# A change to a kernel

A Trainium2 kernel in raw Bass. Each change is traced through the code before it is run; then its result is given, and at the end why.

## The inputs

The reference program's inputs, by name, type and shape:

~~~text
L0_attn_h_t: float32 [1, 2048, 128]
L0_attn_W_DQ: float32 [128, 32]
L0_attn_b_DQ: float32 [32]
L0_attn_W_UQ: float32 [32, 1024]
L0_attn_b_UQ: float32 [1024]
L0_attn_W_DKV: float32 [128, 32]
L0_attn_b_DKV: float32 [32]
L0_attn_W_UK: float32 [32, 1024]
L0_attn_b_UK: float32 [1024]
L0_attn_W_UV: float32 [32, 1024]
L0_attn_b_UV: float32 [1024]
L0_attn_W_QR: float32 [32, 256]
L0_attn_b_QR: float32 [256]
L0_attn_W_KR: float32 [128, 32]
L0_attn_b_KR: float32 [32]
L0_attn_W_O: float32 [1024, 128]
L0_attn_b_O: float32 [128]
L0_ffn_gate_w: float32 [8, 128]
L0_ffn_down_w: float32 [8, 64, 128]
L0_ffn_down_b: float32 [8, 64]
L0_ffn_up_w: float32 [8, 128, 64]
L0_ffn_up_b: float32 [8, 128]
L1_attn_W_emb: float32 [2048, 128]
L1_attn_W_anchor: float32 [64, 64]
L1_attn_W_out: float32 [128, 1024]
L1_attn_b_out: float32 [128]
L1_ffn_w_gate: float32 [128, 8]
L1_ffn_w_g: float32 [8, 128, 176]
L1_ffn_w_u: float32 [8, 128, 176]
L1_ffn_w_d: float32 [8, 176, 128]
~~~

## The kernel

This version passes the check below. Parts that the changes do not touch are left out, as marked.

~~~python
from contextlib import ExitStack
import concourse.bass as bass
from concourse import mybir
ALU = mybir.AluOpType
ACT = mybir.ActivationFunctionType
AX = mybir.AxisListType
F32 = mybir.dt.float32
F32R = mybir.dt.float32r
U32 = mybir.dt.uint32
P = 128
BLK = 512
TPB = BLK // P
EPS = 1e-5
def build_kernel(nc, d, out):
    S, D = d["L0_attn_h_t"].shape[1:]
    NT = S // P
    NB = S // BLK
    C = d["L0_attn_W_DQ"].shape[1]
    H = d["L0_attn_W_QR"].shape[1] // C
    DK = d["L0_attn_W_UQ"].shape[1] // H
# ... lines 21 to 23 left out
    assert D == P and DK == P and NT == 16 and H == 8 and C == 32
    ctx = ExitStack()
    with ctx:
# ... lines 27 to 81 left out
        uq = sb("uq", [C1, H * DK])
        uk = sb("uk", [C1, H * DK])
        uv = sb("uv", [C1, H * DK])
        w_o = sb("w_o", [P, H, D])
        b_o = sb("b_o", [1, D])
        uqT = sb("uqT", [P, H, P])
        ukT = sb("ukT", [P, H, P])
        ukb = sb("ukb", [P, H])
        uvT = sb("uvT", [P, H, C1])
        qr_at = sb("qr_at", [P, H, P])
# ... lines 92 to 97 left out
        w_a_lo = sb("w_a_lo", [P, H1 * A], F32R)
        w_oT = sb("w_oT", [P, HP, D])
        w_v = sb("w_v", [P, H1, D])
        gate0T = sb("gate0T", [P, E])
        gate1_hi = sb("gate1_hi", [P, E], F32R)
        gate1_lo = sb("gate1_lo", [P, E], F32R)
        up_x = sb("up_x", [P, E // 2, D])
        hsum = sb("hsum", [P, NB + 1])
        sel = sb("sel", [P, E // 2, 2, BN])
        sel_dT = sb("sel_dT", [P, P])
        sel_uT = sb("sel_uT", [P, D])
        sel_b = sb("sel_b", [P, 1])
        top_w = sb("top_w", [P, 1])
        pooled = sb("pooled", [P, 1])
        hid0 = sb("hid0", [P, 2, BLK])
        bias0 = sb("bias0", [P, D])
        gb = sb("gb", [E, P])
        g8 = sb("g8", [1, 7, E])
        gi = sb("gi", [1, E], U32)
        g1 = sb("g1", [1, 8])
        nrm2 = sb("nrm2", [P, H1, A])
        attn = ctx.enter_context(ExitStack())
        def sb(name, shape, dt=F32, stack=attn):
            return stack.enter_context(nc.sbuf_tensor(name, shape, dt))
        SH, ONE0, ONE1 = 3 * C, 3 * C + 1, 3 * C + 3
        KBUF = 3
        rest = sb("rest", [P, 467])
        wa_hi = sb("wa_hi", [P, H, P], F32R)
        wa_lo = sb("wa_lo", [P, H, P], F32R)
        kcol = sb("kcol", [P, H])
        kcol_m = sb("kcol_m", [P, H])
        unit = sb("unit", [P, 8])
        kk = sb("kk", [P, S], F32R)
        key = sb("key", [P, KBUF, S], F32R)
        q_rows = sb("q_rows", [P, NB, BLK], F32R)
        q_cols = sb("q_cols", [P, NB, BLK], F32R)
        val = sb("val", [P, NT, C])
        proj = sb("proj", [P, H, D])
        ones_v = sb("ones_v", [P, C])
        mean_v = sb("mean_v", [P, 1])
        nmx = sb("nmx", [P, 2, TPB], F32R)
        E_SH, E_ONE, M_KEY, M_CQ, M_KK, B_CQ, B_CQM = range(7)
        ld_x = [sem(f"ld_x{b}") for b in range(NB)]
        ld_k, ld_p, ld_u, ld_q, ld_w = sem("ld_k"), sem("ld_p"), sem("ld_u"), sem("ld_q"), sem("ld_w")
        N_LD_K, N_LD_P, N_LD_U, N_LD_Q, N_LD_W = 3, 7, 4, 4, 5
        N_ONES, N_CONST = 16, 18
        s_const, s_zero, s_unit = sem("s_const"), sem("s_zero"), sem("s_unit")
        s_st, s_mv, s_ve, s_rstd, s_hn = sem("s_st"), sem("s_mv"), sem("s_ve"), sem("s_rstd"), sem("s_hn")
        s_hT_ps, s_hT = sem("s_hT_ps"), sem("s_hT")
        s_wT_ps, s_wT, s_place = sem("s_wT_ps"), sem("s_wT"), sem("s_place")
        s_a_ps, s_wah, s_wal, s_kb_ps, s_kb = sem("s_a_ps"), sem("s_wah"), sem("s_wal"), sem("s_kb_ps"), sem("s_kb")
        s_bkm = sem("s_bkm")
        s_kk_ps, s_cq_ps, s_val_ps = sem("s_kk_ps"), sem("s_cq_ps"), sem("s_val_ps")
        s_kkh, s_cqh, s_kk, s_cq, s_val, s_qcol = (sem(n) for n in ("s_kkh", "s_cqh", "s_kk", "s_cq", "s_val", "s_qcol"))
        s_g_ps, s_g, s_b_ps, s_gb, s_gbias = sem("s_g_ps"), sem("s_g"), sem("s_b_ps"), sem("s_gb"), sem("s_gbias")
        RING = NT
        CPB = NT // 2
        NBLK = H * NB
        NCHUNK = NBLK * CPB
# ... lines 157 to 163 stand in the diff
        prob = sb("prob", [P, RING, BLK])
        part = sb("part", [P, 2, NG, BLK])
        pair = sb("pair", [P, 2, BLK])
        den_sb = sb("den_sb", [P, BLK])
        den = sb("den", [P, 2, TPB])
        mx = sb("mx", [P, 2, TPB, 4])
        u_sb = sb("u_sb", [P, 2, BLK])
        rden = sb("rden", [P, 2, TPB])
        s_aside = sem("s_aside")
        s_kps, s_kh, s_key = sem("s_kps"), sem("s_kh"), sem("s_key")
        s_mps, s_mrd, s_sel = sem("s_mps"), sem("s_mrd"), sem("s_nmx")
        s_shift = sem("s_shift")
        s_sc, s_exp, s_pv, s_sum = sem("s_sc"), sem("s_exp"), sem("s_pv"), sem("s_sum")
        s_late, s_pair = sem("s_late"), sem("s_pair")
        def begun(n):
            return 4 if n == 0 else 5 * n + 4
        def paired(n):
            return 5 * n + 7
        s_join = sem("s_join")
        s_usb, s_ops, s_rden, s_acc = sem("s_usb"), sem("s_ops"), sem("s_rden"), sem("s_acc")
        s_ones, s_densb, s_dend = sem("s_ones"), sem("s_densb"), sem("s_dend")
        s_den_ps, DEN_PS0 = s_place, 1
        SUMS_AT, OUT_AT = 1, 6
        BANK, BEFORE, holds = {}, {}, {}
        def place_item(item, bank):
            BANK[item], BEFORE[item], holds[bank] = bank, holds.get(bank), item
        turn = 0
        for x in range(2 * LEAD):
            place_item(("rows", x), 3 + x % 4)
# ... lines 193 to 203 stand in the diff
                    todo.append(("sums", n - 2))
                if slot == OUT_AT and 2 <= n < NBLK - 1:
                    todo.append(("out", n - 2))
            for item in todo:
                place_item(item, 3 + turn % 4)
                turn += 1
        for item, bank in ((("sums", NBLK - 3), 4), (("out", NBLK - 3), 6), (("sums", NBLK - 2), 5), (("norm", 0), 3),
                           (("out", NBLK - 2), 5), (("sums", NBLK - 1), 6), (("norm", 1), 4), (("out", NBLK - 1), 5)):
            place_item(item, bank)
        attn.close()
        late = ctx.enter_context(ExitStack())
        def sb(name, shape, dt=F32):
            return late.enter_context(nc.sbuf_tensor(name, shape, dt))
        hT_hi = sb("hT_hi", [P, S], F32R)
        hT_lo = sb("hT_lo", [P, S], F32R)
        w_hi = [sb(f"w_hi{n}", [P, E * M1], F32R) for n in range(3)]
        with ExitStack() as over:
            w_lo = [over.enter_context(nc.sbuf_tensor(f"w_lo{n}", [P, E * M1], F32R)) for n in range(3)]
        w_raw = [sb(f"w_raw{n}", [P, E * M1]) for n in range(3)]
        cen = emb[:, :, :].rearrange("p (b t) d -> p b (t d)", b=2).rearrange("p b (h a) -> p b h a", a=A)
        prb_hT = hT[:, :, :].rearrange("p (b x) n -> p b (x n)", b=2).rearrange("p b (h a) -> p b h a", a=A)
        prb = [prb_hT[:, 0], prb_hT[:, 1], prb2[:, :, :]]
        nrm = [sb("nrm0", [P, H1, A]), hid0[:, :, :].rearrange("p x n -> p (x n)").rearrange("p (h a) -> p h a", a=A), nrm2]
        phalf = [t.rearrange("p (h a) -> p h a", a=A // 2)
                 for t in (sel[:, :, :, :].rearrange("p j k c -> p (j k c)"), up_x[:, :, :].rearrange("p j n -> p (j n)"))]
        tmax = sb("tmax", [P, 2, H1])
        tsum = sb("tsum", [P, 2, H1])
        trec = sb("trec", [P, 2, H1])
        yT, zz = w_out, w_oT
        asum = sb("asum", [P, 4, HP])
        apart = sb("apart", [P, HP, NT])
        top1 = sb("top1", [P, TPB, E])
        idx1 = sb("idx1", [P, TPB, E], U32)
        idf1 = sb("idf1", [P, 2, TPB, E])
        pd = sb("pd", [P, 2, 4, TPB])
        eq = sb("eq", [P, 4, TPB, E])
        gw = sb("gw", [P, NB, TPB, E])
        def layernorm(tag, wait_x, whole, by_scalar=NB, signals=None, first=0):
            names = ("st", "mv", "ve", "rstd", "hn", "ps", "hT", "lo") + (("nmr", "hns") if by_scalar < NB else ())
            s = signals or {n: sem(f"s_{tag}_{n}") for n in names}
            def normed(eng, b):
                if b < by_scalar:
                    eng.wait_ge(s["hn"], TPB * (first + b + 1))
                else:
                    eng.wait_ge(s["hns"], TPB * (b - by_scalar + 1))
            def on_vector_stats(dve, b):
                wait_x(dve, b)
                for i in range(TPB):
                    dve.bn_stats(stats[:, b % 2, i, :], X[:, TPB * b + i, :]).then_inc(s["st"], 1)
                if b >= 2:
                    dve.wait_ge(s["rstd"], first + b - 1)
                    if b - 2 >= by_scalar:
                        dve.wait_ge(s["nmr"], 2 * (b - 2 - by_scalar) + 1)
                for i in range(TPB):
                    dve.wait_ge(s["st"], TPB * (first + b) + i + 1)
                    dve.bn_aggr(mv[:, b % 2, i, :], stats[:, b % 2, i, :]).then_inc(s["mv"], 1)
            def on_gpsimd(pool, b):
                pool.wait_ge(s["mv"], TPB * (first + b + 1))
                if b >= 2:
                    normed(pool, b - 2)
                pool.tensor_scalar(vare[:, b % 2, :], mv[:, b % 2, :, 1], EPS, None, ALU.add).then_inc(s["ve"], 1)
                pool.wait_ge(s["ve"], first + b + 1)
                pool.tensor_tensor(rstd[:, b % 2, :], vare[:, b % 2, :], mhalf[:, :], ALU.pow).then_inc(s["rstd"], 1)
                if b >= by_scalar:
                    pool.tensor_scalar(nmr[:, b % 2, :], mv[:, b % 2, :, 0], -1.0, None, ALU.mult).then_inc(s["nmr"], 1)
                    pool.wait_ge(s["nmr"], 2 * (b - by_scalar) + 1)
                    pool.wait_ge(s["rstd"], first + b + 1)
                    pool.tensor_tensor(nmr[:, b % 2, :], nmr[:, b % 2, :], rstd[:, b % 2, :], ALU.mult).then_inc(s["nmr"], 1)
            def norm(eng, b):
                if b >= by_scalar:
                    eng.wait_ge(s["nmr"], 2 * (b - by_scalar + 1))
                else:
                    eng.wait_ge(s["rstd"], first + b + 1)
# ... lines 277 to 289 left out
            def on_scalar(act, b, bank):
                act.wait_ge(s["ps"], first + b + 1)
# ... lines 292 to 295 left out
            def on_vector_lo(dve, b, bank):
                cols = slice(b * BLK, (b + 1) * BLK)
                dve.wait_ge(s["hT"], first + b + 1)
# ... lines 299 to 332 left out
        def pieces(c):
            first, behind = c * P, (c + 1) * P
            return [(e, max(e * M1, first) - first, min((e + 1) * M1, behind) - first)
                    for e in range(E) if e * M1 < behind and (e + 1) * M1 > first]
# ... lines 337 to 342 left out
        GATE_STEPS, READ_SCORES, DIFF = 11, 2, 4
# ... lines 344 to 355 left out
        with nc.Block() as block:
            @block.sync
            def _(sp):
# ... lines 359 to 373 left out
                for r in (C, 3 * C):
                    sp.dma_start(qr_at[0:C, :, r:r + C], d["L0_attn_W_QR"].rearrange("c (h r) -> c h r", h=H)).then_inc(ld_q, 16)
                    sp.dma_start(qr_at[C:C1, :, r:r + C], d["L0_attn_b_QR"].rearrange("(a h r) -> a h r", a=1, h=H)).then_inc(ld_q, 16)
                load_heads(uv, "UV", ld_w)
                sp.dma_start(b_v[:, :], row("L0_attn_b_DKV").to_broadcast([P, C])).then_inc(ld_w, 16)
                sp.dma_start(w_o[:, :, :], d["L0_attn_W_O"].rearrange("(h k) n -> k h n", h=H)).then_inc(ld_w, 16)
# ... lines 380 to 444 left out
            def _(act):
# ... lines 446 to 465 left out
                def weights_T(j):
                    act.wait_ge(s_wT_ps, j + 1)
                    t_ps = ps[:, 4 + j, 0:H * C1].rearrange("p (h c) -> p h c", h=H)
                    if j == 0:
                        for x in range(3):
                            act.copy(uqT[:, :, x * C:(x + 1) * C], t_ps[:, :, 0:C])
                        act.copy(uqT[:, :, ONE0:ONE1], t_ps[:, :, C:C1].to_broadcast([P, H, 2])).then_inc(s_wT, 1)
# ... lines 473 to 482 left out
                def queries_hi(b, bank):
                    act.wait_ge(s_cq_ps, b + 1)
                    act.activation(q_rows[:, b, :], ps[:, bank, :], ACT.Identity, bias=unit[:, B_CQM:B_CQM + 1],
                                   scale=unit[:, M_CQ:M_CQ + 1]).then_inc(s_cqh, 1)
# ... lines 487 to 489 left out
                def folded():
                    for m in range(2):
                        act.wait_ge(s_g_ps, m + 1)
                        act.copy(proj[:, 4 * m:4 * (m + 1), :], ps[:, BANK["folded", m], :].rearrange("p (h n) -> p h n", h=4)).then_inc(s_g, 1)
                def keys_hi(e, bank):
                    h, b = e // NB, e % NB
                    if e == 4 * NB:
                        act.wait_ge(s_kb, 4)
                    act.wait_ge(s_kps, e + 1)
                    act.activation(key[:, h % KBUF, b * BLK:(b + 1) * BLK], ps[:, bank, :], ACT.Identity, bias=kcol_m[:, h:h + 1],
                                   scale=unit[:, M_KEY:M_KEY + 1]).then_inc(s_kh, 1)
                def sums(n):
                    act.wait_ge(s_pv, NW * (n + 1))
                    if n >= 2:
                        act.wait_ge(s_ops, n - 1)
                    act.copy(u_sb[:, n % 2, :].rearrange("r (i p) -> r i p", i=TPB),
                             ps[:, U, :].rearrange("r (p i) -> r i p", i=TPB)).then_inc(s_usb, 1)
                def sums_out(n):
                    act.wait_ge(s_ones, n + 1)
                    if n >= 1:
                        act.wait_ge(s_dend, 16 * NG * n)
                    if n < NBLK - 1:
                        act.copy(den_sb[:, 0:P], ps[:, BANK["sums", n], 0:P]).then_inc(s_densb, 1)
                    else:
                        act.copy(den_sb[:, :].rearrange("r (i p) -> r i p", i=TPB),
                                 ps[:, BANK["sums", n], :].rearrange("r (p i) -> r i p", i=TPB)).then_inc(s_densb, 1)
                def exponential(n, t):
                    g = NT * n + t
                    act.wait_ge(s_sc, g + 1)
                    if g >= RING and t == 0:
                        act.wait_ge(s_pv, NW * (n - 1) + 1)
                        act.wait_ge(s_sum, begun(n - 1))
                    elif g >= RING and t == 2 * NG:
                        act.wait_ge(s_pv, NW * n)
                        act.wait_ge(s_late, 16 * n)
                    elif g >= RING and t == 3 * NG:
                        act.wait_ge(s_pair, 2 * n)
                    act.activation(prob[:, g % RING, :], ps[:, g % 3, :], ACT.Exp, scale=SCALE).then_inc(s_exp, 1)
                rows_T(0)
                rows_T(1)
                act.wait_ge(s_bkm, 1)
                act.wait_ge(s_bkm, 2)
                latents_hi(0, 0)
                act.wait_ge(s_zero, 3)
                weights_T(0)
                weights_T(1)
                latents_hi(1, U)
                queries_hi(0, 3)
                rows_T(2)
                absorbed_hi(0)
                rows_T(3)
                act.wait_ge(s_kb, 2)
                keys_hi(0, 3)
                keys_hi(1, 5)
                weights_T(2)
                latents_hi(2, 0)
                latents_hi(3, 2)
                keys_hi(2, U)
                keys_hi(3, 0)
                act.wait_ge(s_b_ps, 2)
                act.copy(g_bias[:, :], ps[:, 1, 0:D]).then_inc(s_gbias, 1)
                absorbed_hi(1)
                queries_hi(1, 0)
                for n in range(NBLK):
                    for t in range(NT):
                        if t == 4 and n >= 1:
                            sums(n - 1)
                        if t == 2 * SUMS_AT + 2 and n >= 2:
# ... lines 558 to 567 stand in the diff
                        if n == NBLK - 1 and t == 10:
                            ln0_act(act, 0, 3)
                ln0_act(act, 1, 4)
                sums_out(NBLK - 1)
                sums(NBLK - 1)
                act.wait_ge(s_an_ps, 1)
                act.wait_ge(s_aside, NB + 1)
                act.copy(anchors2[0:A, 0:A], ps[0:A, 0, 0:A]).then_inc(s_an, 1)
                act.copy(anchors2[A:P, A:P], ps[0:A, 0, 0:A]).then_inc(s_an, 1)
                act.activation(gate0T[:, :], ps[:, 0, AT_GATE:AT_GATE + E], ACT.Copy, scale=1.0 / S).then_inc(s_an, 1)
                act.wait_ge(s_up_ps, 1)
                act.copy(up_x[:, :, :], ps[:, 7, :].rearrange("p (j n) -> p j n", j=E // 2)).then_inc(s_upx, 1)
                ln0_act(act, 2, 3)
                def anchors_hi(m):
                    act.wait_ge(s_wa_ps, m + 1)
                    act.copy(w_a_hi[:, m * BLK:(m + 1) * BLK], ps[:, 7 - 2 * m, :]).then_inc(s_wa2, 1)
                def values1(r):
                    act.wait_ge(s_wv_ps, r + 1)
                    act.copy(w_v[:, bass.ds(8 * (r // 2) + r % 2, 4, step=2), :],
                             ps[:, V_BANK[r], :].rearrange("p (h n) -> p h n", h=4)).then_inc(s_wv, 1)
                def hidden(b):
                    act.wait_ge(s_h0_ps, b + 1)
                    if b >= 2:
                        act.wait_ge(s_y0_ps, b - 1)
                    act.activation(hid0[:, b % 2, :], ps[:, 6 + b % 2, :], ACT.Gelu, bias=sel_b[:, :]).then_inc(s_h0, 1)
                for m in range(2):
                    act.wait_ge(s_wo_ps, m + 1)
                    act.copy(w_oT[:, 4 * m:4 * (m + 1), :], ps[:, 1 + m, :].rearrange("p (h n) -> p h n", h=4)).then_inc(s_wo, 1)
                anchors_hi(0)
                anchors_hi(1)
                act.wait_ge(s_gv, 2)
                act.activation(g8[:, EXPD, :], g8[:, TOP, :], ACT.Exp, bias=g1[:, 0:1], accum_out=g1[:, 1:2]).then_inc(s_ge, 1)
                act.activation(warm[:, :], ones_row[:, 0:1], ACT.Gelu)
                ln0_act(act, 3, 4)
                act.wait_ge(s_sd_ps, 1)
                act.copy(sel_dT[:, :], ps[:, 3, 0:P]).then_inc(s_sdT, 1)
                values1(0)
                act.wait_ge(s_gb_ps, 1)
                act.copy(gb[:, :], ps[0:E, 0, AT_GB:AT_GB + P]).then_inc(s_gbc, 1)
                act.wait_ge(s_selb, 1)
                hidden(0)
                act.wait_ge(s_tw, 1)
                act.activation(sel_uT[:, :], ps[:, 2, 0:D], ACT.Copy, scale=top_w[:, :]).then_inc(s_suT, 1)
                act.wait_ge(s_b0_ps, 1)
                act.copy(bias0[:, :], ps[:, 0, AT_BIAS:AT_BIAS + D]).then_inc(s_b0, 1)
                hidden(1)
                hidden(2)
                hidden(3)
                act.activation(warm[:, :], ones_row[:, 0:1], ACT.Exp)
                values1(1)
                ln1_act(act, 0, T1_BANK[0])
                ln1_norm(act, 1)
                values1(2)
                ln1_act(act, 1, T1_BANK[1])
                ln1_norm(act, 2)
                values1(3)
                ln1_act(act, 2, T1_BANK[2])
                for t in range(NT + LAG1):
                    if t == 1:
                        ln1_norm(act, 3)
# ... lines 628 to 700 left out
            def _(pool):
# ... lines 702 to 758 left out
                def spread_row(r, rows):
                    v = spread_f[r:r + rows, :, :]
# ... lines 761 to 774 left out
                def tiles(n, first, count):
                    at = (NT * n + first) % RING
                    return prob[:, at:at + count, :]
# ... lines 778 to 872 left out
            def _(dve):
# ... lines 874 to 890 left out
                def queries_lo(b, bank):
                    dve.wait_ge(s_cqh, b + 1)
                    dve.scalar_tensor_tensor(out=q_rows[:, b, :], in0=ps[:, bank, :], scalar=unit[:, B_CQ:B_CQ + 1],
                                             in1=q_rows[:, b, :].bitcast(F32), op0=ALU.add, op1=ALU.subtract).then_inc(s_cq, 1)
# ... lines 895 to 899 left out
                def keys_lo(e, bank):
                    h, b = e // NB, e % NB
                    part_of = key[:, h % KBUF, b * BLK:(b + 1) * BLK]
                    dve.wait_ge(s_kh, e + 1)
                    dve.scalar_tensor_tensor(out=part_of, in0=ps[:, bank, :], scalar=kcol[:, h:h + 1], in1=part_of.bitcast(F32),
                                             op0=ALU.add, op1=ALU.subtract).then_inc(s_key, 1)
                def chunk_max(lin):
                    n, c = lin // CPB, lin % CPB
                    if lin < LEAD:
                        at = 2 * (c // TPB)
                        dve.wait_ge(s_mps, 2 * lin + 2)
                        dve.tensor_reduce(mx[:, n % 2, c % TPB, at:at + 2], ps[:, BANK["rows", 2 * lin]:BANK["rows", 2 * lin] + 2, :], AX.X,
                                          ALU.max).then_inc(s_mrd, 2)
                        return
                    for j in range(2):
                        at = 2 * (c // TPB) + j
                        dve.wait_ge(s_mps, 2 * lin + j + 1)
                        dve.tensor_reduce(mx[:, n % 2, c % TPB, at:at + 1], ps[:, BANK["rows", 2 * lin + j], :], AX.X,
                                          ALU.max).then_inc(s_mrd, 1)
                def minus_max(n):
                    dve.wait_ge(s_mrd, 2 * CPB * (n + 1))
# ... lines 921 to 931 left out
                    dve.wait_ge(s_val_ps, 1)
                    dve.tensor_tensor(val[:, :, :], ps[:, U, :].rearrange("p (t c) -> p t c", c=C),
                                      b_v[:, :].unsqueeze(1).to_broadcast([P, NT, C]), ALU.add).then_inc(s_val, 1)
                def denominators(n):
                    if n < NBLK - 1:
                        dve.wait_ge(s_dend, 16 * NG * (n + 1))
                        dve.reciprocal(rden[:, n % 2, :], den[:, n % 2, :]).then_inc(s_rden, 1)
                    else:
                        dve.wait_ge(s_den_ps, DEN_PS0 + 1)
                        dve.reciprocal(rden[:, n % 2, :], ps[:, BANK["sums", n], 0:TPB]).then_inc(s_rden, 1)
                def accumulate(n):
                    k = n % NB
                    dve.wait_ge(s_ops, n + 1)
                    if n < NB:
                        dve.wait_ge(s_aside, k + 1)
                    dve.wait_ge(s_rden, n + 1)
                    for i in range(TPB):
                        xt = X[:, TPB * k + i, :]
                        last = dve.scalar_tensor_tensor(out=xt, in0=ps[:, BANK["out", n], i * P:(i + 1) * P], scalar=rden[:, n % 2, i:i + 1], in1=xt,
                                                        op0=ALU.mult, op1=ALU.add)
                    last.then_inc(s_acc, 1)
                dve.memset(qr_at[:, :, :], 0.0).then_inc(s_zero, 1)
                dve.memset(w_cq[:, SH:P], 0.0)
                dve.memset(uqT[:, :, :], 0.0).then_inc(s_zero, 1)
                dve.memset(ukT[:, :, :], 0.0).then_inc(s_zero, 1)
                norm_stats(0)
                norm_stats(1)
                norm(0)
                norm_stats(2)
                norm(1)
                norm_stats(3)
                norm(2)
                dve.wait_ge(s_bkm, 1)
                dve.wait_ge(s_bkm, 2)
                latents_lo(0, 0)
                norm(3)
                latents_lo(1, U)
                queries_lo(0, 3)
                absorbed_lo(0)
                key_biases(0, 6)
                keys_lo(0, 3)
                keys_lo(1, 5)
                latents_lo(2, 0)
                chunk_max(0)
                latents_lo(3, 2)
                chunk_max(1)
                keys_lo(2, U)
                keys_lo(3, 0)
                for lin in range(2, CPB):
                    chunk_max(lin)
                    if lin == 4:
                        dve.wait_ge(s_b_ps, 1)
                        dve.wait_ge(ld_w, 16 * N_LD_W)
                        dve.tensor_tensor(g_b[:, :], ps[0:1, 1, 0:D], b_o[:, :], ALU.add).then_inc(s_gb, 1)
                minus_max(0)
                queries_lo(1, 0)
                absorbed_lo(1)
                key_biases(1, 1)
                for lin in range(CPB, LEAD):
# ... lines 991 to 1006 stand in the diff
                            accumulate(n - 2)
                        if n == NBLK - 2 and slot == 7:
                            ln0_stats(dve, 0)
                        if n == NBLK - 1:
                            if slot == 0:
                                ln0_norm(dve, 0)
                            elif slot == 3:
                                denominators(n - 2)
                                accumulate(n - 2)
                                ln0_stats(dve, 1)
                            elif slot == 5:
                                ln0_norm(dve, 1)
                            elif slot == 7:
                                denominators(n - 1)
                                accumulate(n - 1)
                                ln0_stats(dve, 2)
                ln0_norm(dve, 2)
                denominators(NBLK - 1)
                accumulate(NBLK - 1)
                ln0_stats(dve, 3)
                dve.wait_ge(ln0["hT"], NB + 3)
                dve.tensor_reduce(hsum[:, NB:NB + 1], hsum[:, 0:NB - 1], AX.X, ALU.add).then_inc(s_pooled, 1)
                ln0_norm(dve, 3)
                dve.wait_ge(s_pool_ps, 1)
                dve.wait_ge(s_pooled, 1)
                dve.tensor_tensor(pooled[:, :], ps[:, 0, AT_POOL:AT_POOL + 1], hsum[:, NB:NB + 1], ALU.add).then_inc(s_pooled, 1)
                done = [0]
                def step(ins):
                    ins.then_inc(s_gv, 1)
                    done[0] += 1
                    dve.wait_ge(s_gv, done[0])
                logits = ps[0:1, 0, AT_LOGIT:AT_LOGIT + E]
                dve.wait_ge(s_lg, 1)
                step(dve.max(g8[:, TOP, :], logits))
                step(dve.tensor_scalar(g1[:, 0:1], g8[:, TOP, 0:1], -1.0, None, ALU.mult))
                step(dve.max_index(gi[:, :], g8[:, TOP, :], logits))
                step(dve.tensor_copy(g8[:, IDX, :], gi[:, :]))
                dve.tensor_tensor(g8[:, OH0:OH1 + 1, :], iota8[0:1, :].unsqueeze(1).to_broadcast([1, 2, E]),
                                  g8[:, IDX, 0:2].unsqueeze(2).to_broadcast([1, 2, E]), ALU.is_equal).then_inc(s_oh, 1)
                dve.wait_ge(s_oh_ps, 2)
                dve.tensor_tensor(sel[:, :, :, :].rearrange("p j k c -> p (j k) c"), half_eye[:, :].unsqueeze(1).to_broadcast([P, E, BN]),
                                  ps[:, 0, AT_OH:AT_OH + E].unsqueeze(2).to_broadcast([P, E, BN]), ALU.mult).then_inc(s_pick, 1)
                dve.wait_ge(s_ge, 1)
                step(dve.scalar_tensor_tensor(out=g1[:, 2:3], in0=g1[:, 1:2], scalar=1e-8, in1=g8[:, EXPD, 0:1], op0=ALU.mult, op1=ALU.add))
                step(dve.tensor_tensor(g1[:, 3:4], g1[:, 2:3], g8[:, EXPD, 1:2], ALU.add))
                step(dve.reciprocal(g1[:, 4:5], g1[:, 3:4]))
                step(dve.tensor_scalar(g1[:, 5:7], g8[:, EXPD, 0:2], g1[:, 4:5], None, ALU.mult))
                dve.wait_ge(s_oh, 1)
                step(dve.tensor_tensor(g8[:, CW0:CW1 + 1, :], g8[:, OH0:OH1 + 1, :], g1[:, 5:7].unsqueeze(2).to_broadcast([1, 2, E]), ALU.mult))
                step(dve.tensor_tensor(g8[:, IDX, :], g8[:, CW0, :], g8[:, CW1, :], ALU.add))
                dve.wait_ge(s_su_ps, 1)
                dve.tensor_copy(sel_b[:, :], ps[:, 2, D:D + 1]).then_inc(s_selb, 1)
                def anchors_lo(m):
                    cols = slice(m * BLK, (m + 1) * BLK)
                    dve.wait_ge(s_wa2, m + 1)
                    dve.tensor_tensor(w_a_lo[:, cols], ps[:, 7 - 2 * m, :], w_a_hi[:, cols].bitcast(F32), ALU.subtract).then_inc(s_wa_lo, 1)
                def stream0(b):
                    dve.wait_ge(s_y0_ps, b + 1)
                    dve.wait_ge(s_xb, b + 1)
# ... lines 1066 to 1130 left out
                def gate_top(b):
                    first = GATE_STEPS * b
# ... lines 1133 to 1137 left out
                    dve.wait_ge(s_d1, first + 1)
# ... lines 1139 to 1141 left out
                    dve.wait_ge(s_d1, first + READ_SCORES)
                    dve.tensor_copy(idf1[:, b % 2, :, :], idx1[:, :, :]).then_inc(s_d1, 1)
                    dve.tensor_tensor(pd[:, b % 2, 0, :], top1[:, :, 1], top1[:, :, 0], ALU.subtract).then_inc(s_d1, 1)
                def gate_weights(b):
                    first = GATE_STEPS * b
                    dve.wait_ge(s_d1, first + DIFF)
# ... lines 1148 to 1152 left out
                    dve.wait_ge(s_d1, first + 8)
# ... lines 1154 to 1156 left out
                    dve.wait_ge(s_d1, first + 10)
# ... lines 1158 to 1216 left out
            def _(pe):
# ... lines 1218 to 1222 left out
                def weights_T(j, w):
                    for h in range(H):
                        last = pe.transpose(ps[:, 4 + j, h * C1:(h + 1) * C1], w[:, h * DK:(h + 1) * DK], ident[0:C1, 0:C1])
                    last.then_inc(s_wT_ps, 1)
                def spin(count, bank):
                    for _ in range(count):
# ... lines 1229 to 1231 left out
                def queries(b, bank):
                    pe.matmul(ps[:, bank, :], w_cq[:, :], hT[:, b, :], start=True, stop=True).then_inc(s_cq_ps, 1)
# ... lines 1234 to 1246 left out
                def folded():
                    for h in range(H):
                        for j in range(NG):
                            last = pe.matmul(ps[C * j:C * (j + 1), BANK["folded", h // 4], (h % 4) * D:(h % 4 + 1) * D], uvT[:, h, 0:C],
# ... lines 1251 to 1253 left out
                def chunks_read(count):
                    pe.wait_ge(s_mrd, 2 * min(count, NCHUNK))
                def keys(e, bank):
                    h, b = e // NB, e % NB
                    cols = kk[:, b * BLK:(b + 1) * BLK]
                    pe.matmul(ps[:, bank, :], wa_hi[:, h, :], cols, start=True, stop=False)
                    pe.matmul(ps[:, bank, :], wa_lo[:, h, :], cols, start=False, stop=True).then_inc(s_kps, 1)
                def half_rows(lin, j):
                    n, c = lin // CPB, lin % CPB
                    h, k = n // NB, n % NB
                    i, half = c % TPB, c // TPB
                    if n % NB == 0 and i == 0 and j == 0:
                        pe.wait_ge(s_key, NB * h + 2 * (half + 1))
                    if h == 0 and c == 0 and j == 0:
                        pe.wait_ge(s_cq, k + 1)
                    c0 = (2 * half + j) * BLK
                    pe.matmul(ps[:, BANK["rows", 2 * lin + j], :], q_rows[:, k, i * P:(i + 1) * P], key[:, h % KBUF, c0:c0 + BLK],
                              start=True, stop=True).then_inc(s_mps, 1)
                def rows(lin):
                    half_rows(lin, 0)
                    half_rows(lin, 1)
# ... lines 1275 to 1282 left out
                def bank_read(item):
                    kind, x = BEFORE[item]
                    if kind == "rows":
                        pe.wait_ge(s_mrd, x + 1)
                    elif kind == "keys":
                        pe.wait_ge(s_key, x + 1)
                    elif kind == "queries":
                        pe.wait_ge(s_cq, x + 1)
                    elif kind == "folded":
                        pe.wait_ge(s_g, x + 1)
                    elif kind == "norm":
                        pe.wait_ge(ln0["hT"], NB + x + 1)
                    elif kind == "sums":
                        pe.wait_ge(s_densb, x + 1)
                    elif kind == "out":
                        pe.wait_ge(s_acc, x + 1)
                def output(n):
                    bank_read(("out", n))
# ... lines 1301 to 1303 left out
                    for i in range(TPB):
                        last = pe.matmul(ps[:, BANK["out", n], i * P:(i + 1) * P], u_sb[:, n % 2, i * P:(i + 1) * P], proj[:, n // NB, :],
# ... lines 1306 to 1320 left out
                def totals(n):
                    if n == 0:
                        pe.wait_ge(s_const, N_CONST)
                    bank_read(("sums", n))
                    pe.wait_ge(s_join, 16 * (n + 1))
                    parts = [fin[:, g, :] for g in range(2)]
                    for g, of in enumerate(parts):
                        for x in range(NG):
                            last = pe.matmul(ps[C * x:C * (x + 1), BANK["sums", n], 0:P], ones_v[:, :], of[:, x * P:(x + 1) * P],
                                             start=(g == 0), stop=(g == len(parts) - 1))
                    last.then_inc(s_ones, 1)
                def last_totals(g):
                    n = NBLK - 1
                    if g == 2:
                        bank_read(("sums", n))
                    pe.wait_ge(s_exp, NT * n + NG * (g + 1))
                    for x in range(NG):
                        last = pe.matmul(ps[C * x:C * (x + 1), BANK["sums", n], :], ones_v[:, :], prob[:, (NT * n + NG * g + x) % RING, :],
# ... lines 1339 to 1341 left out
                def first_totals():
                    n = NBLK - 1
                    pe.wait_ge(s_sum, begun(n))
                    for g in range(NG):
                        pe.matmul(ps[C * g:C * (g + 1), BANK["sums", n], :], ones_v[:, :], part[:, n % 2, g, :], start=False, stop=False)
                def last_denominators():
                    pe.wait_ge(s_densb, NBLK)
                    for i in range(TPB):
                        last = pe.matmul(ps[:, BANK["sums", NBLK - 1], i:i + 1], den_sb[:, i * P:(i + 1) * P], mean_v[:, :], start=True, stop=True)
# ... lines 1351 to 1364 left out
                queries(0, 3)
                rows_T(2)
                pe.wait_ge(s_wT, 2)
                pe.wait_ge(s_place, 1)
                pe.wait_ge(ld_q, 16 * N_LD_Q)
                absorbed(0)
                key_biases(0, 6)
                rows_T(3)
                pe.wait_ge(s_wal, 1)
                pe.wait_ge(s_kk, 1)
                pe.wait_ge(s_cq, 1)
                keys(0, 3)
                pe.wait_ge(s_kk, 2)
                keys(1, 5)
                pe.wait_ge(ld_w, 16 * N_LD_W)
                pe.wait_ge(s_kb, 1)
                weights_T(2, uv)
                pe.wait_ge(s_hT, 3)
                latents(2, 0)
                pe.wait_ge(s_hT, 4)
                latents(3, 2)
                rows(0)
                pe.wait_ge(s_wT, 3)
                rows(1)
                pe.wait_ge(s_kk, 3)
                keys(2, U)
                pe.wait_ge(s_kk, 4)
                keys(3, 0)
                chunks_read(1)
                rows(2)
                chunks_read(2)
                rows(3)
                for h in range(H):
                    last = pe.matmul(ps[0:1, 1, 0:D], uvT[:, h, C:C1], w_o[:, h, :], start=(h == 0), stop=(h == H - 1))
                last.then_inc(s_b_ps, 1)
                chunks_read(3)
                rows(4)
                chunks_read(4)
                rows(5)
                absorbed(1)
                chunks_read(5)
                rows(6)
                pe.wait_ge(s_gb, 1)
                key_biases(1, 1)
                pe.wait_ge(s_const, N_ONES)
                pe.matmul(ps[:, 1, 0:D], ones_row[:, :], g_b[:, :], start=True, stop=True).then_inc(s_b_ps, 1)
                chunks_read(6)
                rows(7)
                queries(1, 0)
                for t in range(2 * TPB):
                    values(t)
                chunks_read(7)
                rows(8)
                chunks_read(8)
                rows(9)
                for t in range(2 * TPB, 3 * TPB):
                    values(t)
                pe.wait_ge(s_kb, 3)
                pe.wait_ge(s_gbias, 1)
                pe.wait_ge(s_cq, 2)
# ... lines 1425 to 1445 stand in the diff
                            last.then_inc(s_val_ps, 1)
                        if slot == 5 and n == 0:
                            bank_read(("folded", 0))
                            bank_read(("folded", 1))
                            folded()
                        if slot == OUT_AT and 2 <= n < NBLK - 1:
                            output(n - 2)
                        if slot == 6:
                            weighted(n, 0)
                        if slot == 1 and n >= 1:
                            weighted(n - 1, 1)
                        if slot == SUMS_AT and n >= 2:
                            totals(n - 2)
                        if n == NBLK - 1:
                            if slot == 2:
                                output(n - 2)
                            elif slot == 4:
                                totals(n - 1)
                                bank_read(("norm", 0))
                                ln0_pe(pe, 0, 3)
                            elif slot == 7:
                                output(n - 1)
                                last_totals(2)
                                bank_read(("norm", 1))
                                ln0_pe(pe, 1, 4)
                                weigh(n, range(2 * NG, 3 * NG))
                                first_totals()
                last_totals(3)
                weigh(NBLK - 1, range(3 * NG, NT))
                pe.wait_ge(s_exp, NT * NBLK)
                pe.wait_ge(ld_l1a, 16 * N_LD_L1A)
                pe.wait_ge(ld_l0, 16 * N_LD_L0)
                last_denominators()
                output(NBLK - 1)
                pe.transpose(ps[0:A, 0, 0:A], anchor[:, :], ident[0:A, 0:A])
                pe.transpose(ps[:, 0, AT_GATE:AT_GATE + E], gate0[:, :], ident[0:E, 0:E]).then_inc(s_an_ps, 1)
                for j in range(E // 2):
                    last = pe.transpose(ps[:, 7, j * P:(j + 1) * P], up0[:, 2 * j:2 * (j + 1), :].rearrange("p e c -> p (e c)"), ident[:, :])
                last.then_inc(s_up_ps, 1)
                pe.wait_ge(ln0["hT"], NB + 1)
                ln0_pe(pe, 2, 3)
                for m in range(2):
                    for q in range(4):
                        hp = 4 * m + q
                        last = pe.transpose(ps[:, 1 + m, q * P:(q + 1) * P], w_out[:, hp * P:(hp + 1) * P], ident[:, :])
                    last.then_inc(s_wo_ps, 1)
                def anchor_weights(m):
                    if m == 0:
                        pe.wait_ge(s_upx, 1)
                    else:
                        pe.wait_ge(s_acc, NBLK)
                    for q in range(4):
                        last = pe.matmul(ps[:, 7 - 2 * m, q * P:(q + 1) * P], emb[:, 4 * m + q, :], anchors2[:, :], start=True, stop=True)
                    last.then_inc(s_wa_ps, 1)
                def value(r, q):
                    h = 8 * (r // 2) + 2 * q + r % 2
                    side = slice((h % 2) * A, (h % 2 + 1) * A)
                    return pe.matmul(ps[:, V_BANK[r], q * P:(q + 1) * P], emb[side, HP + h // 2, :], w_oT[side, h // 2, :], start=True, stop=True)
                def values1(r):
# ... lines 1505 to 1773 left out
def kernel(**inputs):
# ... lines 1775 to 1785 left out
    for i, (shape, dtype) in enumerate(_OUTS):
        dt = _mybir.dt.from_np(_np.dtype(dtype))
        outs.append(nc.dram_tensor(f"out_{i}_dram", shape, dt, kind="ExternalOutput").ap())
# ... lines 1789 to 1792 left out
~~~

## The check

Each version is built for the chip and then run in the instruction-level simulator with its race detector on. The run must end, and the outputs must be finite and agree with the reference within bounds. A version can fail by a data race, a semaphore race, a deadlock, NaN or inf, wrong values, a read of memory that it has not written, or a refusal by the build. The simulator fills memory that was never written with NaN and refuses most reads of bytes that still belong to an earlier tile. The race detector takes semaphore waits and drains, with what follows from them, as order. Queue order serves between TensorE's matmuls and transposes, except in the row-tile case below; on another engine it does not order a compute instruction's write after an earlier compute instruction's read, whatever the distance. It also counts as data races, when nothing orders them, two engines on one PSUM bank and 32-partition quadrant, reads included; two matmuls from different row tiles of one tiling mode into one bank and quadrant; and two Pool instructions in which different Q7 cores both read or both write the same 16 partitions, the cores being counted from each operand's start partition. A wait on an engine's compute instruction covers its earlier compute instructions. Most reads of SBUF or PSUM bytes last written under another tensor's name are refused, padding included.

## Change 1, to the kernel above

~~~diff
--- before.py
+++ after.py
@@ -157,7 +157,16 @@
         NG = P // C
         NW = NT // (2 * NG)
         LEAD = CPB + 2
-        KLEAD = NB
+        AHEAD = 2
+        KLEAD = NB + 1
+        def row_pairs(n, slot):
+            first = CPB * n + slot + LEAD + (min(slot // 2, AHEAD) if n == 0 else AHEAD)
+            count = 2 if n == 0 and slot in range(1, 2 * AHEAD, 2) else 1
+            return [lin for lin in range(first, first + count) if lin < NCHUNK]
+        def key_parts(n, slot):
+            if n == 0 and slot in (0, 4):
+                return [NB + slot // 4]
+            return [n + KLEAD] if slot == 0 and n + KLEAD < H * NB else []
         U = 7
         A_BANK = (4, 2)
         KB_AT = H * C1
@@ -193,11 +202,11 @@
         for n in range(NBLK):
             todo = []
             for slot in range(CPB):
-                lin = CPB * n + slot + LEAD
-                if lin < NCHUNK:
+                for lin in row_pairs(n, slot):
                     todo += [("rows", 2 * lin), ("rows", 2 * lin + 1)]
-                if slot == 0 and n + KLEAD < NBLK:
-                    todo += [("keys", n + KLEAD)] + ([("queries", n + 2)] if n < 2 else [])
+                todo += [("keys", e) for e in key_parts(n, slot)]
+                if slot == 0 and n < 2:
+                    todo.append(("queries", n + 2))
                 if slot == 5 and n == 0:
                     todo += [("folded", 0), ("folded", 1)]
                 if slot == SUMS_AT and 2 <= n < NBLK - 1:
@@ -558,10 +567,11 @@
                             sums_out(n - 2)
                         if t == 10 and n == NBLK - 1:
                             sums_out(n - 1)
-                        if t == 2 and n + KLEAD < H * NB:
-                            keys_hi(n + KLEAD, BANK["keys", n + KLEAD])
-                            if n < 2:
-                                queries_hi(n + 2, BANK["queries", n + 2])
+                        if t % 2 == 0 and t >= 2:
+                            for e in key_parts(n, t // 2 - 1):
+                                keys_hi(e, BANK["keys", e])
+                        if t == 2 and n < 2:
+                            queries_hi(n + 2, BANK["queries", n + 2])
                         if t == 12 and n == 0:
                             folded()
                         exponential(n, t)
@@ -991,16 +1001,15 @@
                     chunk_max(lin)
                 for n in range(NBLK):
                     for slot in range(CPB):
-                        lin = CPB * n + slot + LEAD
-                        if lin < NCHUNK:
+                        for lin in row_pairs(n, slot):
                             chunk_max(lin)
-                        if slot == 1 and n + KLEAD < H * NB:
-                            keys_lo(n + KLEAD, BANK["keys", n + KLEAD])
-                            if n < 2:
-                                queries_lo(n + 2, BANK["queries", n + 2])
+                        for e in key_parts(n, slot - 1):
+                            keys_lo(e, BANK["keys", e])
+                        if slot == 1 and n < 2:
+                            queries_lo(n + 2, BANK["queries", n + 2])
                         if slot == 2 and n == 0:
                             values()
-                        if slot == 5 and n < NBLK - 1:
+                        if slot == 5 - AHEAD and n < NBLK - 1:
                             minus_max(n + 1)
                         if slot == OUT_AT and 2 <= n < NBLK - 1:
                             denominators(n - 2)
@@ -1425,21 +1434,25 @@
                 pe.wait_ge(s_wal, 2)
                 for n in range(NBLK):
                     for slot in range(CPB):
-                        lin = CPB * n + slot + LEAD
+                        lins = row_pairs(n, slot)
                         scores(n, 2 * slot)
-                        if lin < NCHUNK:
+                        for lin in lins[:1]:
                             bank_read(("rows", 2 * lin))
                             half_rows(lin, 0)
                         scores(n, 2 * slot + 1)
-                        if lin < NCHUNK:
+                        for lin in lins[:1]:
                             bank_read(("rows", 2 * lin + 1))
                             half_rows(lin, 1)
-                        if slot == 0 and n + KLEAD < H * NB:
-                            bank_read(("keys", n + KLEAD))
-                            keys(n + KLEAD, BANK["keys", n + KLEAD])
-                            if n < 2:
-                                bank_read(("queries", n + 2))
-                                queries(n + 2, BANK["queries", n + 2])
+                        for lin in lins[1:]:
+                            for j in range(2):
+                                bank_read(("rows", 2 * lin + j))
+                                half_rows(lin, j)
+                        for e in key_parts(n, slot):
+                            bank_read(("keys", e))
+                            keys(e, BANK["keys", e])
+                        if slot == 0 and n < 2:
+                            bank_read(("queries", n + 2))
+                            queries(n + 2, BANK["queries", n + 2])
                         if slot == 1 and n == 0:
                             for t in range(3 * TPB, NT):
                                 last = values(t)
~~~

### Trace

1. The diff, hunk by hunk.
 - Hunk 1 (line 157): `AHEAD = 2`, `KLEAD = NB + 1`, and the new helpers `row_pairs` and `key_parts`.
 - Hunk 2 (line 193): the plan of PSUM banks 3 to 6 (`BANK`, `BEFORE`) takes row and key items from the helpers.
 - Hunk 3 (line 558, ScalarE): `keys_hi` runs at every even t >= 2 for the parts of slot t//2 - 1, and `queries_hi` stays at t == 2. Touches `key`, `q_rows`, `s_kh`, `s_cqh`.
 - Hunk 4 (line 991, VectorE): each slot's `chunk_max` calls, then `keys_lo` for the previous slot's parts. `minus_max(n + 1)` moves from slot 5 to slot 3. Touches `mx`, `nmx`, `s_mrd`, `s_key`, `s_cq`.
 - Hunk 5 (line 1425, TensorE): the second row pair of a slot follows `scores(n, 2 * slot + 1)` and precedes keys and queries. Touches `s_mps`, `s_kps`, `s_cq_ps`.

2. Constants: S = 2048, so NT = 16, NB = 4, CPB = 8, LEAD = 10, NBLK = 32, NCHUNK = 256. `row_pairs` at n = 0 gives slot 0: 10; slot 1: 11, 12; slot 2: 13; slot 3: 14, 15; slot 4: 16; slots 5 to 7: 17 to 19. At n = 1, slot 0, first = 8 + 10 + 2 = 20. At n = 15, slot 0 it is 132. At n = 30, slot 3 it is 255, and later values are filtered out. No chunk is skipped or repeated.

3. `key_parts` at n = 0 gives 4 at slot 0 and 5 at slot 4. At n = 1, slot 0 it gives 6, at n = 13 it gives 18, and at n = 26 it gives 31. At n = 27, 32 < 32 is false. Parts 4 to 31 come once each, in order. The call `key_parts(0, -1)` gives an empty list, and ScalarE reaches slot 4 at t = 10. Coverage holds.

4. Are key parts ready for the first row of a head? Chunk 32h is issued at 8n + slot = 32h - 12, so n = 4h - 2, slot 4. It waits `s_key` >= 4h + 2. Part 4h + 1 is issued at n = 4h - 4 for h >= 2, and at n = 0, slot 4 for h = 1. The other half, chunk 32h + 4 at n = 4h - 1, slot 0, waits for 4h + 4; part 4h + 3 is issued at n = 4h - 2, slot 0, with its low part on VectorE in slot 1. These waits can be met.

5. Does the earlier key write overrun a buffer? `KBUF = 3`. Head 3 starts with part 12 at n = 7, into the buffer of head 0, whose last scores belong to n = 3. `keys_hi` waits `s_kps` >= e + 1, posted by a matmul issued behind those scores. The Trainium skill says matmuls complete in program order. The overwrite is covered.

6. Does `minus_max(n + 1)` at slot 3 find its maxima? It waits `s_mrd` >= 16(n + 2). At n = 0 VectorE has queued chunks through 15, which is 32 increments, matching 32. For n >= 1 slot 3 processes 8n + 15, the last chunk of block n + 1. The first chunk of block n + 2, which shares an `mx` half with block n, still comes afterwards at slot 4. Lines 921 to 931 are left out, so the guard on `nmx` is not shown.

7. Queries: chunk 16 at n = 0, slot 4 waits `s_cq` >= 3, and `queries_lo(2)` sits in slot 1 on VectorE. Chunk 24 at n = 1, slot 4 waits for 4, and `queries_lo(3)` is in slot 1 of n = 1. By count alone this closes, provided slot 1 of n = 0 is passed.

8. The bank plan. The first loop places rows 0 to 19 on `3 + x % 4`; then `turn` starts at 0. For n = 0, slot 0: rows 20 on bank 3, rows 21 on bank 4, keys 4 on bank 5, queries 2 on bank 6. Slot 1: rows 22 on 3, rows 23 on 4, rows 24 on 5, rows 25 on 6. Hence `BEFORE[("rows", 24)]` is `("keys", 4)` and `BEFORE[("rows", 25)]` is `("queries", 2)`.

9. TensorE in n = 0, slot 1 has `lins` = [11, 12]. Rows 22 and 23 wait for rows 20 and 21 (`s_mrd` >= 21 and 22), which VectorE supplies through `chunk_max(10)` in slot 0. Then `for lin in lins[1:]` reaches `bank_read(("rows", 24))`. Its branch is `pe.wait_ge(s_key, x + 1)` with x = 4, so `s_key` >= 5. Parts 0 to 3, done before the loop, leave it at 4. The fifth increment is that of `keys_lo(4, ...)`.

10. Where does VectorE stand? In slot 1 it runs `for lin in row_pairs(n, slot): chunk_max(lin)`, so `chunk_max(11)` and then `chunk_max(12)`, and only afterwards `for e in key_parts(n, slot - 1): keys_lo(...)`. `chunk_max(12)` is past LEAD, so it executes `dve.wait_ge(s_mps, 2 * lin + j + 1)` = 25 for j = 0. `s_mps` gets one increment per `half_rows`. Rows 0 to 23 give 24, and the 25th is posted by `half_rows(12, 0)`, behind the wait of step 9.

11. Is there an escape? ScalarE can finish `keys_hi(4)` at t = 2 and post `s_kh`, but that only enables `keys_lo(4)`, which is queued behind the blocked wait. The Trainium skill (PSUM page) describes the VectorE queue as strict FIFO, so nothing passes it. No printed line outside `keys_lo` increments `s_key`, and none outside `half_rows` increments `s_mps`. The cycle is TensorE on `s_key` >= 5, VectorE on `s_mps` >= 25. Under the old plan slot 1 held one pair only, and rows 24 came in slot 2, after `keys_lo(4)`.

12. Remaining places. Slot 3 (rows 28 to 31) has rows 24 to 27 before it, consumed by `chunk_max` in order, so that double slot adds no such cycle. Slot 4 places rows 32, 33 and keys 5 on banks 3, 4 and 5; rows 34 takes bank 6 and rows 35 bank 3 in slot 5. Neither waits on keys 5. Operands are the same kinds as before, and no tensor grows.

13. Weighing: the only fault found is the cycle in n = 0, slot 1. It depends on counts and queue order alone, so every schedule meets it, and the open point on `nmx` lies later at slot 3. The forecast is a deadlock: TensorE waits at rows 24 for key part 4, while VectorE waits for rows 24 before it handles key part 4.

Verdict before the run: it deadlocks (chance of passing: 2 in 100).

### Result

The version deadlocked.

~~~text
DeadlockException: Deadlock detected!
simulate(): machine quiescent with 65 timeline(s) still parked — deadlock:
  core 0 I-2643: parked on SemWait { wait: SyncWait { sync_type: semaphore, id: 137, ant_name: Some("s_cq"), wait_mode: sem_ge_imm, wait_value: Some(3), wait_reg: None }, receive_overhead_ns: 35 }
  core 0 I-3849: parked on SemWait { wait: SyncWait { sync_type: semaphore, id: 149, ant_name: Some("s_mps"), wait_mode: sem_ge_imm, wait_value: Some(25), wait_reg: None }, receive_overhead_ns: 7 }
  core 0 I-524: parked on SemWait { wait: SyncWait { sync_type: semaphore, id: 153, ant_name: Some("s_sc"), wait_mode: sem_ge_imm, wait_value: Some(5), wait_reg: None }, receive_overhead_ns: 8 }
[cut]
~~~

## Trying a fix

Steps 9 and 10 found it: the message's `s_mps` 25 is `chunk_max(12)`, while `s_sc` 5 is ScalarE at t = 4. `s_cq` 3 awaits `queries_lo(2)`, also queued behind `chunk_max(12)` and needed by rows 25. Both low parts must run between the slot's two chunks.

~~~diff
--- before.py
+++ after.py
@@ -1002,5 +1002,6 @@
                 for n in range(NBLK):
                     for slot in range(CPB):
-                        for lin in row_pairs(n, slot):
+                        lins = row_pairs(n, slot)
+                        for lin in lins[:1]:
                             chunk_max(lin)
                         for e in key_parts(n, slot - 1):
@@ -1008,4 +1009,6 @@
                         if slot == 1 and n < 2:
                             queries_lo(n + 2, BANK["queries", n + 2])
+                        for lin in lins[1:]:
+                            chunk_max(lin)
                         if slot == 2 and n == 0:
                             values()
~~~

After `chunk_max(11)`, VectorE can raise `s_key` to 5 and `s_cq` to 3 from work TensorE issued in slot 0, so rows 24 and 25 can start and `chunk_max(12)` can end. Chunk order and counts stay; chunk 15 still precedes `minus_max(1)`. Keys 5 actually lies on bank 3 before folded 1, whose wait is met by `keys_lo(5)` after chunk 17. The left-out body of `minus_max` is the main remaining risk, and a modest one. Chance of passing: 87 in 100.

The patched version passed the check.

The pass confirms that the cycle is gone and that the simulator finds no later fault, the left-out body of `minus_max` included; the patched version was not run on a chip. The patch cures the fault and gives up no part of the change. "Both low parts must run between the slot's two chunks" is too strict: they must only precede `chunk_max(12)`, and by the counts they could also precede `chunk_max(11)`.

## Why change 1 failed

An in-order engine that releases a bank's previous holder and also reads that bank's next item must do the release before it waits for the next item. VectorE has to finish keys 4 before it waits for rows 24, and queries 2 before it waits for rows 25. The printed part of the message does not show the wait on `s_key`; that side of the cycle is read from the code, and the passing patch bears it out. The rule comes from the code's waits and from the strict FIFO that the PSUM page gives VectorE, so a chip would hang too (not run). Before the change, one pair per slot kept those rows in slot 2, behind both low parts.

The trace in hindsight. The forecast was right. Steps 8 to 10 decided it: the bank order and the two waits that face each other.

Step 12 is false in "rows 32, 33 and keys 5 on banks 3, 4 and 5; rows 34 takes bank 6 and rows 35 bank 3". Counting on from rows 25 on bank 6, rows 32 and 33 take banks 5 and 6, keys 5 bank 3, rows 34 bank 4 and rows 35 bank 5. Its finding that neither of rows 34 and 35 waits on keys 5 still holds; folded 1, next on bank 3, does.

Step 5 relied on score lines left out, and step 6 left the `nmx` guard open; the patched version passed with both unchanged, which settles them for the check.

To carry over. When a change adds or moves items in a rotating PSUM bank plan, or reorders the work that reads them, list each item's previous bank holder and the engine that releases it. Where that engine also reads the new item, check that its in-order queue releases the holder before it waits for the new item; where another engine releases it, check that this release does not wait in turn on the new item.
